# A change to a kernel

A Trainium2 kernel in raw Bass. Each change is traced through the code before it is run; then its result is given, and at the end why.

## The inputs

The reference program's inputs, by name, type and shape:

~~~text
L0_attn_x: float32 [8, 512, 256]
L0_attn_w_kv_down: float32 [256, 64]
L0_attn_w_kv_up_k: float32 [64, 256]
L0_attn_w_kv_up_v: float32 [64, 256]
L0_attn_w_q_down: float32 [256, 128]
L0_attn_w_q_up: float32 [128, 256]
L0_attn_w_k_rope: float32 [256, 16]
L0_attn_w_q_rope: float32 [256, 16]
L0_attn_w_out: float32 [256, 256]
L0_ffn_W1: float32 [1024, 256]
L0_ffn_W2: float32 [256, 1024]
L0_ffn_W3: float32 [1024, 256]
L0_c: float32 [8, 256]
L0_wmod: float32 [256, 1536]
~~~

## The kernel

This version passes the check below. Parts that the changes do not touch are left out, as marked.

~~~python
import concourse.bass as bass
from concourse import mybir
from contextlib import ExitStack
def adaln_block(nc, x_in, first_in, wmod, wq_in, wb_in, w1t, w3t, w2t, trig_in, hada_in, out):
    f32 = mybir.dt.float32
    f32r = mybir.dt.float32r
    ALU = mybir.AluOpType
    ACT = mybir.ActivationFunctionType
    AX = mybir.AxisListType
    P = 128
    B, S, D = x_in.shape
    TT = S // P
    DT = D // P
    HD = trig_in.shape[0] // 4
    HEADS = D // HD
    LAT = P - trig_in.shape[0]
    HID = w1t.shape[1]
    HT = HID // P
    J = 4
    NG = HEADS // J
    STEPS = NG * TT
    LEAD = 6
    PART = 2 * HD
    MROW = 3 * PART
    SCALE = float(1.0 / (2 * HD) ** 0.5)
    EPS = 1e-5
    TILES = J * STEPS
    STACK_DMAS = 3 + 6
    LOADED = 16 * STACK_DMAS
    FW = HT * D // S
    MAXB, SCB, PVB, MISC = 0, 3, 6, 7
    GB, UB, OB = 0, 2, 4
    ctx = ExitStack()
    sem = lambda name: ctx.enter_context(nc.semaphore(name))
    sb = lambda name, shape, dt=f32: ctx.enter_context(nc.sbuf_tensor(name, shape, dt))
    flat = lambda t: t.rearrange("p a s -> p (a s)")
    with ctx:
        ps = ctx.enter_context(nc.psum_tensor("ps", [P, 8, 512], f32))
        inv_dram = nc.dram_tensor("inv_dram", (2 * J, S), f32, kind="Internal").ap()
        gates_dram = nc.dram_tensor("gates_dram", (B, 2 * D), f32, kind="Internal").ap()
# ... lines 41 to 51 left out
        Q_LO, Q_HI, K_HI, K_LO = range(4)
        kv = sb("kv", [P, S], f32r)
        trig = sb("trig", [P, S])
        rope_c, rope_s = trig, sb("rope_s", [PART, S])
# ... lines 56 to 61 left out
        QS = J * S // P
# ... lines 63 to 73 left out
        def layer(*tensors):
            with ExitStack() as region:
                return [region.enter_context(nc.sbuf_tensor(*tensor)) for tensor in tensors]
# ... lines 77 to 86 left out
        _, wmod_sb, wq_raw, wb_raw, _, hid_lo = layer(
            ("places_0_to_2", [P, (NG - 1) * J * 2 * S], f32), ("wmod_sb", [P, DT, 6 * D + 2 * D], f32),
            ("wq_raw", [P, 2 * D], f32), ("wb_raw", [P, 4 * D], f32), ("rest_of_probs", [P, 2 * J * S - 6 * D], f32),
            ("hid_lo", [P, HT, S], f32r))
        first_in_sb, wmod_a, wmod_b, w_in, trig_in_sb = (sem(n) for n in ("first_in_sb", "wmod_a", "wmod_b", "w_in", "trig_in_sb"))
# ... lines 92 to 96 left out
        consts, ones_set = sem("consts"), sem("ones_set")
# ... lines 98 to 102 left out
        pv_done, pv_copied, pv_parted = sem("pv_done"), sem("pv_copied"), sem("pv_parted")
        misc_full, tail_full = sem("misc_full"), sem("tail_full")
        kv_hi_done, kv_lo_done = sem("kv_hi_done"), sem("kv_lo_done")
        rope_mul, rope_added = sem("rope_mul"), sem("rope_added")
# ... lines 107 to 110 left out
        neg_ready, max_loaded = sem("neg_ready"), sem("max_loaded")
# ... lines 112 to 114 left out
        gate_loaded, y_gated_done, x1_done = sem("gate_loaded"), sem("y_gated_done"), sem("x1_done")
# ... lines 116 to 118 left out
        fw_scaled, fw_stage = sem("fw_scaled"), sem("fw_stage")
        gate_full, up_full, silu_done, hid_done = (sem(n) for n in ("gate_full", "up_full", "silu_done", "hid_done"))
# ... lines 121 to 123 left out
        TASKS = [
# ... lines 125 to 130 left out
        FIRST, SECOND = ("ln", "nxt"), ("cur", "ln", "nxt")
        MIDDLE, LAST = ("prev", "cur", "ln", "nxt"), ("prev", "cur", "ln", "ffn")
        class Body:
            def __init__(self, b, kinds, normalised=None):
                self.b, self.kinds = b, kinds
                self.prev, self.cur, self.nxt, self.ffn = (k in kinds for k in ("prev", "cur", "nxt", "ffn"))
                self.normalised = normalised or (b + 2, 0)
                self.tasks = [t for t in TASKS if t[2] in kinds]
            def at(self, step):
                return [t[1] for t in self.tasks if t[0] == step]
            def used(self, name):
                uses = lambda kinds: sum(t[2] in kinds for t in TASKS)
                here = [t[1] for t in self.tasks].index(name)
                if self.kinds == FIRST:
                    return here
                if self.kinds == SECOND:
                    return uses(FIRST) + here
                return self.b * uses(MIDDLE) + (uses(FIRST) + uses(SECOND) - uses(MIDDLE) + here)
# ... lines 149 to 169 left out
        def on(engine, body):
            body(Body(-1, FIRST))
            body(Body(0, SECOND))
            with engine.Fori(1, B - 2) as b:
                body(Body(b, MIDDLE))
            body(Body(B - 2, MIDDLE, (0, 1)))
            body(Body(B - 1, LAST))
        turn = [at % 3 if at < TILES - 1 else 1 for at in range(TILES)]
        ago = [next(d for d in range(1, TILES) if turn[at - d] == turn[at]) for at in range(TILES)]
        def on2(engine, body):
            body(0, True)
            with engine.Fori(1, B - 1) as b:
                body(b, True)
            body(B - 1, False)
        def wait(engine, semaphore, value):
            if not isinstance(value, int) or value > 0:
                engine.wait_ge(semaphore, value)
        def max_at(body, s):
            u = s + LEAD
            if u < STEPS:
                return (body.b, u // TT, u % TT) if body.cur else None
            return (body.b + 1, (u - STEPS) // TT, u % TT) if body.nxt else None
        def terms_of(a, b):
            return ((a[0], b[0]), (a[1], b[0]), (a[0], b[1]))
        transpose_at = lambda first_body: HT - 1 if first_body else 4
        TAIL_OUT_AT = 5
        NORMALISE_AT = 9
        block = ctx.enter_context(nc.Block())
        @block.sync
        def _(sp):
            sp.dma_start(first[:, :], first_in).then_inc(first_in_sb, 16)
            sp.dma_start(x[:, 0, :, :], x_in[0].rearrange("(t p) d -> p t d", p=P)).then_inc(x_first, 16)
            wmod_rows = wmod.rearrange("(t p) n -> p t n", p=P)
            sp.dma_start(wmod_sb[:, :, 0:2 * D], wmod_rows[:, :, 0:2 * D]).then_inc(wmod_a, 16)
            sp.dma_start(wq_raw[:, :], wq_in).then_inc(w_in, 16)
            sp.dma_start(wb_raw[:, :], wb_in).then_inc(w_in, 16)
            sp.dma_start(trig[LAT:P, :], trig_in).then_inc(trig_in_sb, 16)
            sp.dma_start(wmod_sb[:, :, 2 * D:6 * D], wmod_rows[:, :, 2 * D:6 * D]).then_inc(wmod_b, 16)
            sp.dma_start(x[:, 1, :, :], x_in[1].rearrange("(t p) d -> p t d", p=P)).then_inc(x_second, 16)
            def move(to, source, signals):
                sp.dma_start(to.bitcast(f32), source.bitcast(f32)).then_inc(signals, 16)
# ... lines 211 to 227 left out
            def load_max(n, g):
                wait(sp, neg_ready, NG * n + g + 1)
                move(stack[g][MROW:MROW + 1, :, 0, :], neg_max[:, :], max_loaded)
            def part_pv(n, g):
                i, rows = g // 2, slice(J * HD * (g % 2), J * HD * (g % 2 + 1))
                wait(sp, pv_copied, NG * n + g + 1)
                if g == 2:
                    wait(sp, attn_lo_done, DT * n)
                sp.dma_start(attn[rows, i, :], pv_sb[0:P:2, :]).then_inc(pv_parted, 16)
                sp.dma_start(sums[:, g % 2, :], pv_sb[1:P:2 * HD, :]).then_inc(pv_parted, 16)
            def spread_inverses(n, i):
                wait(sp, recip_done, DT * n + i + 1)
                sp.dma_start(inv_dram.rearrange("(a j) (r q) -> (j r) a q", a=2, q=QS), sums[:, :, :]).then_inc(inv_sent, 16)
                wait(sp, inv_sent, 16 * (DT * n + i + 1))
                sp.dma_start(inv[:, i, :], inv_dram.rearrange("h (o s) -> h o s", o=1)
                             .to_broadcast([2 * J, HD, S])).then_inc(inv_loaded, 16)
            def load_gate(row, which):
                sp.dma_start(gate_now[:, :], gates_dram[row, which * D:(which + 1) * D]
                             .rearrange("(o d) -> o d", o=1).to_broadcast([P, D])).then_inc(gate_loaded, 16)
            def body(k):
                if k.prev:
                    wait(sp, y_gated_done, 2 * (k.b - 1))
                    part_pv(k.b - 1, NG - 1)
                    load_gate(k.b - 1, 0)
                if k.cur:
                    load_stack(k.b, NG - 1, k.prev)
                    load_max(k.b, 1)
                if k.prev:
                    spread_inverses(k.b - 1, 1)
                if k.ffn:
                    sp.wait_ge(stack_loaded[NG - 1], LOADED * B)
                    sp.dma_start(w3_raw[:, :, :], w3t.rearrange("(t p) h -> p t h", p=P)).then_inc(w_loaded[1], 16)
                    sp.dma_start(w1_raw[:, :, :], w1t.rearrange("(t p) h -> p t h", p=P)).then_inc(w_loaded[0], 16)
                if k.cur:
                    part_pv(k.b, 0)
                    load_max(k.b, 2)
                if k.ffn:
                    sp.wait_ge(sc_full, TILES * k.b + J * TT)
                    sp.dma_start(w2_raw[:, :, :], w2t.rearrange("(t p) d -> p t d", p=P)).then_inc(w_loaded[2], 16)
                if k.nxt:
                    load_stack(k.b + 1, 0, k.cur)
                if k.cur:
                    part_pv(k.b, 1)
                if k.nxt:
                    load_stack(k.b + 1, 1, k.cur)
                if k.cur:
                    load_max(k.b, 3)
                    spread_inverses(k.b, 0)
                if k.nxt:
                    load_stack(k.b + 1, 2, k.cur)
                if k.cur:
                    part_pv(k.b, 2)
                    wait(sp, attn_lo_done, DT * k.b + 1)
                if k.nxt:
                    load_max(k.b + 1, 0)
                if not k.cur:
                    sp.wait_ge(gate_sb, 1)
                    sp.dma_start(gates_dram, gate_row).then_inc(gates_sent, 16)
                    for b in range(2, B):
                        sp.dma_start(x[:, b, :, :], x_in[b].rearrange("(t p) d -> p t d", p=P)).then_inc(x_rest, 16)
                    sp.dma_start(hada[:, :], hada_in).then_inc(x_rest, 16)
                    sp.wait_ge(gates_sent, 16)
# ... lines 290 to 302 left out
        def _(pe):
            def modulation(bank, chunks):
                for i, chunk in enumerate(chunks):
                    for t in range(DT):
                        col = chunk * D + t * P
                        for kt in range(DT):
                            last = nc.tensor.matmul(ps[:, bank, (i * DT + t) * B:(i * DT + t + 1) * B],
                                                    wmod_sb[:, kt, col:col + P], silu_ct[:, kt, :],
                                                    start=kt == 0, stop=kt == DT - 1)
                last.then_inc(mod_psum, 1)
# ... lines 313 to 317 left out
                last = nc.tensor.matmul(ps[:, PVB, t * D:(t + 1) * D], wq_raw[:, t * P:(t + 1) * P],
                                        wq_raw[:, D:2 * D], start=True, stop=True)
            last.then_inc(wq_psum, 1)
            def later_modulation():
                pe.wait_ge(wmod_b, 16)
                modulation(SCB, (3, 4))
                for i, chunk in enumerate((2, 5)):
                    for kt in range(DT):
                        last = nc.tensor.matmul(ps[0:B, SCB + 1, i * D:(i + 1) * D], silu_ct[:, kt, :],
                                                wmod_sb[:, kt, chunk * D:(chunk + 1) * D],
                                                start=kt == 0, stop=kt == DT - 1)
                last.then_inc(gate_psum, 1)
            def product(dst, pairs, n_terms, start=True):
                for i, (a, b) in enumerate(pairs):
                    last = nc.tensor.matmul(dst, a, b, start=start and i == 0, stop=i == n_terms - 1)
                return last
            def transposed(bank, n):
                for t in range(TT):
                    last = nc.tensor.transpose(ps[:, bank, t * P:(t + 1) * P], xn[:, t, n * P:(n + 1) * P], ident)
                return last
            def project_out(bank, n):
                for i in range(2):
                    tokens = slice((2 * n + i) * P, (2 * n + i + 1) * P)
                    pairs = [(a[:, kt, tokens], w[:, 2 + kt, :])
                             for a, w in terms_of((attn_hi, attn_lo), (wb_hi, wb_lo)) for kt in range(DT)]
                    last = product(ps[:, bank, i * D:(i + 1) * D], pairs, len(pairs))
                return last
            def prob_v(b, s):
                pg, pt = divmod(s, TT)
                wait(pe, exp_done, TILES * b + J * (s + 1))
                if pt == 0:
                    wait(pe, v_ready, NG * b + pg + 1)
                    wait(pe, pv_copied, NG * b + pg)
                for j in range(J):
                    last = nc.tensor.matmul(ps[2 * HD * j:2 * HD * (j + 1), PVB, :],
                                            v_ones[:, pt, J * pg + j, :, :].rearrange("p d o -> p (d o)"),
                                            probs[:, s % 2, j, :], start=pt == 0, stop=pt == TT - 1)
                last.then_inc(pv_done, 1)
# ... lines 356 to 396 left out
            def body(k):
                if k.kinds == SECOND:
                    pe.wait_ge(ones_set, NG)
                    pe.wait_ge(consts, 2)
                    pe.wait_ge(mod_sb, 4)
                    pe.wait_ge(gate_sb, 1)
                for s in range(STEPS):
                    g, kt = divmod(s, TT)
                    ahead = max_at(k, s)
                    if k.kinds == FIRST and s == 0:
                        pe.wait_ge(mod_sb, 2)
                    if k.kinds == FIRST and s == 3:
                        pe.wait_ge(w_hi_done, 3)
                        pe.wait_ge(w_lo_done, 2)
                        pe.wait_ge(wq_lo_done, 1)
                    if k.kinds == FIRST and s == STEPS - LEAD:
                        later_modulation()
                    def max_tile(j):
                        n, mg, qt = ahead
                        if qt == 0 and j == 0:
                            wait(pe, stack_loaded[mg], LOADED * (n + 1))
                        at = J * (TT * mg + qt) + j
                        tile = TILES * n + at
                        wait(pe, max_free, tile + (1 - ago[at]))
                        nc.tensor.matmul(ps[:, MAXB + turn[at], :], stack[mg][0:MROW, j, 0, qt * P:(qt + 1) * P],
                                         stack[mg][0:MROW, j, 1, :], start=True, stop=True).then_inc(max_full, 1)
                    def score_tile(j):
                        if kt == 0 and j == 0:
                            wait(pe, max_loaded, 16 * (NG * k.b + g + 1))
                        at = J * s + j
                        wait(pe, exp_done, TILES * k.b + (at + 1 - ago[at]))
                        nc.tensor.matmul(ps[:, SCB + turn[at], :], stack[g][0:MROW + 1, j, 1, kt * P:(kt + 1) * P],
                                         stack[g][0:MROW + 1, j, 0, :], start=True, stop=True).then_inc(sc_full, 1)
                    for half in (0, 2):
                        for j in (half, half + 1):
                            if ahead:
                                max_tile(j)
                            if k.cur:
                                score_tile(j)
                        for name in k.at(s) if half == 0 else ():
                            task(k, name)
                        if half == 0 and s > 0 and k.cur:
                            prob_v(k.b, s - 1)
                        if half == 0 and s == 0 and k.prev:
                            prob_v(k.b - 1, STEPS - 1)
            on(pe, body)
            def body2(b, nxt):
                n = b + B
                wait(pe, h_hi_done, DT * (n + 1))
                wait(pe, h_lo_done, DT * (n + 1))
                first_body = isinstance(b, int) and b == 0
                for m in range(HT):
                    cols = slice(m * P, (m + 1) * P)
                    for bank, full, read, (w_hi, w_lo), split in (
                            (GB, gate_full, silu_done, (w1_hi, w1_lo), w1_split),
                            (UB, up_full, hid_done, (w3_hi, w3_lo), w3_split)):
                        if first_body and m == 0:
                            pe.wait_ge(split, DT)
                        wait(pe, read, HT * b + m - 1)
                        pairs = [(w[:, kt, cols], h[:, kt, :])
                                 for w, h in terms_of((w_hi, w_lo), (h_hi, h_lo)) for kt in range(DT)]
                        product(ps[:, bank + m % 2, :], pairs, len(pairs)).then_inc(full, 1)
                        if first_body and m == 0 and bank == GB:
                            prob_v(B - 1, STEPS - 1)
                    if first_body and m == TAIL_OUT_AT:
                        pe.wait_ge(attn_lo_done, DT * B)
                        pe.wait_ge(fw_scaled, FW)
                        pe.wait_ge(pv_copied, NG * B)
                        for i, bank in enumerate((MISC, PVB)):
                            project_out(bank, i).then_inc(tail_full, 1)
                    if m == transpose_at(first_body) and nxt:
                        wait(pe, out_free, TT * b)
                        wait(pe, xn_done, 2 * (n + 2))
                        for t2 in range(DT):
                            transposed(OB + t2, t2).then_inc(t_full, 1)
                if first_body:
                    pe.wait_ge(y_gated_done, 2 * B)
                    pe.wait_ge(w2_split, DT)
                wait(pe, h_ready, DT * (n + 2) if nxt else DT * (n + 1))
                wait(pe, out_free, TT * b)
                for m in range(HT):
                    wait(pe, hid_hi_done, HT * b + m + 1)
                    wait(pe, hid_lo_done, HT * b + m + 1)
                    for t in range(TT):
                        rows = slice(t * P, (t + 1) * P)
                        for i, (h, w) in enumerate(terms_of((hid_hi, hid_lo), (w2_hi, w2_lo))):
                            last = nc.tensor.matmul(ps[:, OB + t, 0:D], h[:, m, rows], w[:, m, :],
                                                    start=m == 0 and i == 0, stop=m == HT - 1 and i == 2)
                        if m == HT - 1:
                            last.then_inc(out_full, 1)
            on2(pe, body2)
        @block.scalar
        def _(act):
# ... lines 490 to 494 left out
            act.wait_ge(wq_psum, 1)
            nc.scalar.copy(flat(wq_hi[:, :, :]), ps[:, PVB, :]).then_inc(w_hi_done, 1)
            def modulate(n, i, bank):
                if i == 0:
                    wait(act, mod_copied, n + 1)
                nc.scalar.activation(h_raw[:, i, :], ps[:, bank, :], ACT.Identity,
                                     scale=mod_now[:, 2 + i:3 + i], bias=mod_now[:, i:i + 1]).then_inc(h_ready, 1)
            def h_hi_part(n, i):
                wait(act, h_ready, DT * n + i + 1)
                nc.scalar.copy(h_hi[:, i, :], h_raw[:, i, :]).then_inc(h_hi_done, 1)
            def copy_pv(n, g):
                wait(act, pv_done, STEPS * n + TT * (g + 1))
                wait(act, pv_parted, 32 * (NG * n + g))
                nc.scalar.copy(pv_sb[:, :], ps[:, PVB, :]).then_inc(pv_copied, 1)
            def attn_hi_part(n, i):
                wait(act, norm_done, DT * n + i + 1)
                wait(act, y_gated_done, 2 * n)
                nc.scalar.copy(attn_hi[:, i, :], attn[:, i, :]).then_inc(attn_hi_done, 1)
            def body(k):
                for s in range(STEPS):
                    for j in range(J):
                        if s % TT == 0 and j == J - 1:
                            if s == 0 and k.prev:
                                copy_pv(k.b - 1, NG - 1)
                            elif s and k.cur:
                                copy_pv(k.b, s // TT - 1)
                        if (s, j) == (7, 0) and k.prev:
                            attn_hi_part(k.b - 1, 1)
                        if (s, j) == (13, 2) and k.cur:
                            attn_hi_part(k.b, 0)
                        if j == J // 2:
                            for name in k.at(s):
                                read_task(k, name)
                        if s in (1, 2) and j == 0:
                            h_hi_part(k.b + 1, s - 1)
                        if k.cur:
                            exponentials(k, s, j)
                        if k.ffn and j == J - 1:
                            split_weights(k, s)
            def exponentials(k, s, j):
                wait(act, sc_full, TILES * k.b + J * s + j + 1)
                if j == 0:
                    wait(act, pv_done, STEPS * k.b + s - 1)
                nc.scalar.activation(probs[:, s % 2, j, :], ps[:, SCB + turn[J * s + j], :], ACT.Exp, scale=SCALE).then_inc(exp_done, 1)
            def split_weights(k, s):
                for at, loaded, done, hi, raw, g in ((8, w_loaded[1], w3_hi_done, w3_hi, w3_raw, 1),
                                                     (12, w_loaded[0], w1_hi_done, w1_hi, w1_raw, 2)):
                    if s in (at, at + 1):
                        if s == at:
                            act.wait_ge(loaded, 16)
                            act.wait_ge(sc_full, TILES * k.b + J * TT * (g + 1))
                        nc.scalar.copy(hi[:, s - at, :], raw[:, s - at, :]).then_inc(done, 1)
            def read_task(k, name):
                bank = MISC
                n = int(name[-1]) if name[-1].isdigit() else 0
                if name[:2] == "hT":
                    if n == 0:
                        wait(act, x1_done, 2 * (k.b - 1))
                        wait(act, h_lo_done, DT * (k.b + 1))
                        wait(act, lo_done, 4 * (k.b + 1))
                    wait(act, misc_full, k.used(name) + 1)
                    modulate(k.b + 1, n, bank)
                elif name == "kvrope":
                    wait(act, v_evac, 2 * (k.b + 1))
                    wait(act, misc_full, k.used(name) + 1)
                    nc.scalar.copy(kv[0:LAT, :], ps[0:LAT, bank, :]).then_inc(kv_hi_done, 1)
                elif name[0] in "qk":
                    wait(act, stack_loaded[2 * n + 1], LOADED * (k.b + 1))
                    wait(act, misc_full, k.used(name) + 1)
                    nc.scalar.copy(parts[:, n, Q_HI if name[0] == "q" else K_HI, :], ps[:, bank, :]).then_inc(hi_done, 1)
                elif name[0] == "v":
                    wait(act, v_ready, NG * (k.b + 1))
                    wait(act, misc_full, k.used(name) + 1)
                    nc.scalar.copy(v_new[:, 2 * n:2 * n + 2, :], ps[:, bank, :].rearrange("p (t d) -> p t d", t=2)).then_inc(v_evac, 1)
                elif name[:4] == "maxT":
                    nb = k.b + 1 if n == 0 else k.b
                    wait(act, max_loaded, 16 * (NG * nb + n))
                    wait(act, misc_full, k.used(name) + 1)
                    nc.scalar.activation(neg_max[:, :], ps[0:J, bank, :], ACT.Copy, scale=-1.0).then_inc(neg_ready, 1)
                elif name[:2] == "fw":
                    wait(act, misc_full, k.used(name) + 1)
                    nc.scalar.activation(w2_mix[:, :, :].rearrange("p t d -> p (t d)")[:, n * S:(n + 1) * S],
                                         ps[:, bank, :], ACT.Copy, scale=float(HID ** -0.5)).then_inc(fw_scaled, 1)
            on(act, body)
            copy_pv(B - 1, NG - 1)
            def body2(b, nxt):
                first_body = isinstance(b, int) and b == 0
                for m in range(HT + 1):
                    if m < HT:
                        wait(act, gate_full, HT * b + m + 1)
                        wait(act, hid_done, HT * b + m - 1)
                        nc.scalar.activation(silu_sb[:, m % 2, :], ps[:, GB + m % 2, :], ACT.Silu).then_inc(silu_done, 1)
                    if m >= 1:
                        wait(act, hid_done, HT * b + m)
                        nc.scalar.copy(hid_hi[:, m - 1, :], hid[:, (m - 1) % 2, :]).then_inc(hid_hi_done, 1)
                    if first_body and m == TAIL_OUT_AT - 1:
                        attn_hi_part(B - 1, 1)
                    if first_body and m in (5, 6):
                        half = slice((m - 5) * HT // 2, (m - 4) * HT // 2)
                        act.wait_ge(fw_stage, 6)
                        nc.scalar.copy(w2_hi[:, half, :], w2_raw[:, half, :]).then_inc(w2_hi_done, 1)
                    if m == transpose_at(first_body) + 1 and nxt:
                        n = b + (B + 1)
                        if first_body:
                            act.wait_ge(x1_done, 2 * B)
                        else:
                            act.wait_ge(res_done, TT * b)
                        for i in range(DT):
                            wait(act, t_full, DT * b + i + 1)
                            modulate(n, i, OB + i)
                if nxt:
                    n = b + (B + 1)
                    wait(act, up_full, HT * b + HT)
                    for i in range(DT):
                        h_hi_part(n, i)
            on2(act, body2)
        @block.vector
        def _(dve):
            def statistics(n, at, t):
                nc.vector.bn_stats(stats[:, t, :], x[:, at, t, :]).then_inc(stats_done, 1)
            def aggregates(n, n_mod=None):
                wait(dve, stats_done, TT * (n + 1))
                if n_mod is not None:
                    at, part = n_mod
                    nc.vector.tensor_copy(mod_now[:, :], mod_t[:, at, 4 * part:4 * part + 4]).then_inc(mod_copied, 1)
                for t in range(TT):
                    nc.vector.bn_aggr(mean_var[:, t, :], stats[:, t, :]).then_inc(aggr_done, 1)
            nc.vector.memset(eps_c[:, :], EPS)
            nc.vector.memset(half_c[:, :], -0.5).then_inc(consts, 1)
            for g in range(2):
                nc.vector.memset(stack[g][MROW:MROW + 1, :, 1, :].bitcast(f32), 1.0).then_inc(ones_set, 1)
            dve.wait_ge(x_first, 16)
            for t in range(TT):
                statistics(0, 0, t)
            aggregates(0)
            def modulation(half, bank):
                dve.wait_ge(mod_psum, half + 1)
                modp = ps[:, bank, 0:4 * B].rearrange("p (i b) -> p b i", b=B)
                for i in range(2):
                    nc.vector.tensor_scalar(mod_t[:, :, 4 * half + 2 * i:4 * half + 2 * i + 2], modp[:, :, 2 * i:2 * i + 2],
                                            float(i), None, ALU.add).then_inc(mod_sb, 1)
            modulation(0, MISC)
            dve.wait_ge(mod_sb, 2)
            nc.vector.tensor_copy(mod_now[:, :], mod_t[:, 0, 0:4]).then_inc(mod_copied, 1)
            dve.wait_ge(rstd_done, 1)
            for t in range(TT):
                last = nc.vector.tensor_scalar(xn[:, t, :], x[:, 0, t, :], mean_var[:, t, 0:1],
                                               rstd[:, t:t + 1], ALU.subtract, ALU.mult)
                if t % 2:
                    last.then_inc(xn_done, 1)
            dve.wait_ge(w_hi_done, 3)
            nc.vector.tensor_tensor(flat(wq_lo[:, :, :]), ps[:, PVB, :], flat(wq_hi[:, :, :]).bitcast(f32), ALU.subtract).then_inc(wq_lo_done, 1)
            def later_modulation():
                modulation(1, SCB)
                dve.wait_ge(gate_psum, 1)
                gate_in = ps[0:B, SCB + 1, :]
                nc.vector.tensor_scalar(gate_sign, gate_in, 0.0, 2.0, ALU.is_ge, ALU.mult).then_inc(gate_step, 1)
                dve.wait_ge(gate_step, 1)
                nc.vector.tensor_scalar(gate_sign, gate_sign, -1.0, None, ALU.add).then_inc(gate_step, 1)
                dve.wait_ge(gate_step, 2)
                nc.vector.tensor_tensor(gate_row, gate_in, gate_sign, ALU.mult).then_inc(gate_step, 1)
                dve.wait_ge(gate_step, 3)
                nc.vector.scalar_tensor_tensor(out=gate_row, in0=gate_row, scalar=0.25, in1=gate_sign,
                                               op0=ALU.max, op1=ALU.mult).then_inc(gate_sb, 1)
                for g in (2, 3):
                    nc.vector.memset(stack[g][MROW:MROW + 1, :, 1, :].bitcast(f32), 1.0).then_inc(ones_set, 1)
            def layer_norm(n, at, part, s, j):
                if s == 0:
                    if j == 0:
                        wait(dve, h_ready, DT * n)
                    statistics(n, at, j)
                elif s == 1 and j == 0:
                    aggregates(n, (at, part))
            def invert_sums(n, i):
                wait(dve, pv_parted, 32 * (NG * n + 2 * i + 2))
                nc.vector.reciprocal(sums[:, :, :], sums[:, :, :]).then_inc(recip_done, 1)
            def normalise_attn(n, i):
                wait(dve, inv_loaded, 16 * (DT * n + i + 1))
                nc.vector.tensor_tensor(attn[:, i, :], attn[:, i, :], inv[:, i, :], ALU.mult).then_inc(norm_done, 1)
            def gate_attn(n, i, bank):
                if i == 0:
                    wait(dve, gate_loaded, 16 * (n + 1))
                ga = gate_now[:, :].rearrange("p (o d) -> p o d", o=1).to_broadcast([P, 2, D])
                nc.vector.tensor_tensor(y_gated[:, 2 * i:2 * i + 2, :], ps[:, bank, :].rearrange("p (t d) -> p t d", t=2),
                                        ga, ALU.mult).then_inc(y_gated_done, 1)
            def body(k):
                for s in range(STEPS):
                    if k.kinds == FIRST and s == STEPS - LEAD:
                        later_modulation()
                    for j in range(J):
                        if j == J // 2:
                            for name in k.at(s):
                                read_task(k, name)
                        if k.nxt and (s, j) in ((3, 3), (4, 0)):
                            read_kvrope(k, s)
                        if max_at(k, s):
                            reduce_max(*max_at(k, s), j)
                        if k.nxt and s in (NORMALISE_AT, NORMALISE_AT + 1):
                            if (s, j) == (NORMALISE_AT, 0) and k.kinds == FIRST:
                                dve.wait_ge(x_second, 16)
                            if (s, j) == (NORMALISE_AT, 0) and k.kinds == SECOND:
                                dve.wait_ge(x_rest, 16 * (B - 1))
                            layer_norm(k.b + 2, *k.normalised, s - NORMALISE_AT, j)
                        if (s, j) == (2, 0) and k.prev:
                            invert_sums(k.b - 1, 1)
                        if (s, j) == (6, 0) and k.prev:
                            normalise_attn(k.b - 1, 1)
                        if (s, j) == (10, 0) and k.cur:
                            invert_sums(k.b, 0)
                        if (s, j) == (12, 3) and k.cur:
                            normalise_attn(k.b, 0)
                    if k.ffn and s in (13, 14):
                        dve.wait_ge(w1_hi_done, s - 12)
                        nc.vector.tensor_tensor(w1_lo[:, s - 13, :], w1_raw[:, s - 13, :], w1_hi[:, s - 13, :].bitcast(f32), ALU.subtract).then_inc(w1_split, 1)
            def butterfly(stage):
                h = 1 << stage
                src, dst = (w2_mix, w2_raw) if stage % 2 == 0 else (w2_raw, w2_mix)
                a, c = (v[:, :, :].rearrange("p (n two h) d -> p n two (h d)", two=2, h=h) for v in (src, dst))
                dve.wait_ge(*((fw_stage, 2 * stage) if stage else (fw_scaled, FW)))
                nc.vector.tensor_tensor(c[:, :, 0, :], a[:, :, 0, :], a[:, :, 1, :], ALU.add).then_inc(fw_stage, 1)
                nc.vector.tensor_tensor(c[:, :, 1, :], a[:, :, 0, :], a[:, :, 1, :], ALU.subtract).then_inc(fw_stage, 1)
            def reduce_max(n, mg, qt, j):
                at = J * (TT * mg + qt) + j
                wait(dve, max_full, TILES * n + at + 1)
                nc.vector.tensor_reduce(out=maxima[mg % 2][:, qt, j:j + 1], in_=ps[:, MAXB + turn[at], :],
                                        axis=AX.X, op=ALU.max).then_inc(max_free, 1)
            def read_kvrope(k, s):
                bank = MISC
                if s == 3:
                    wait(dve, kv_hi_done, k.b + 2)
                    nc.vector.tensor_tensor(kv[LAT:P, :], ps[0:LAT, bank, :], kv[0:LAT, :].bitcast(f32), ALU.subtract).then_inc(kv_lo_done, 1)
                else:
                    nc.vector.tensor_tensor(rope_s[:, :], ps[LAT + PART:P, bank, :], trig[LAT + PART:P, :], ALU.mult).then_inc(rope_mul, 1)
            def read_task(k, name):
                bank = MISC
                n = int(name[-1]) if name[-1].isdigit() else 0
                if name == "kvrope":
                    wait(dve, rlo_done, k.b + 1)
                    wait(dve, misc_full, k.used(name) + 1)
                    if k.kinds == FIRST:
                        dve.wait_ge(trig_in_sb, 16)
                    nc.vector.tensor_tensor(rope_c[0:PART, :], ps[LAT:LAT + PART, bank, :], trig[LAT:LAT + PART, :], ALU.mult).then_inc(rope_mul, 1)
                elif name[:3] == "out":
                    wait(dve, misc_full, k.used(name) + 1)
                    if n == 0:
                        wait(dve, h_lo_done, DT * (k.b + 2))
                    gate_attn(k.b - 1, n, bank)
                elif name[0] in "qk":
                    order = 2 * n + (name[0] == "k")
                    hi, lo = (parts[:, n, i, :] for i in ((Q_HI, Q_LO) if name[0] == "q" else (K_HI, K_LO)))
                    wait(dve, stack_loaded[2 * n + 1], LOADED * (k.b + 1))
                    wait(dve, hi_done, 4 * (k.b + 1) + order + 1)
                    nc.vector.tensor_tensor(lo, ps[:, bank, :], hi.bitcast(f32), ALU.subtract).then_inc(lo_done, 1)
            on(dve, body)
            def body2(b, nxt):
                first_body = isinstance(b, int) and b == 0
                for m in range(HT + 1):
                    if m < HT:
                        wait(dve, silu_done, HT * b + m + 1)
                        wait(dve, up_full, HT * b + m + 1)
                        wait(dve, hid_lo_done, HT * b + m - 1)
                        nc.vector.tensor_tensor(hid[:, m % 2, :], ps[:, UB + m % 2, :], silu_sb[:, m % 2, :], ALU.mult).then_inc(hid_done, 1)
                    if m >= 1:
                        wait(dve, hid_hi_done, HT * b + m)
                        nc.vector.tensor_tensor(hid_lo[:, m - 1, :], hid[:, (m - 1) % 2, :],
                                                hid_hi[:, m - 1, :].bitcast(f32), ALU.subtract).then_inc(hid_lo_done, 1)
                    if first_body and m in (1, 2, 3):
                        butterfly(m - 1)
                    if first_body and m == 1:
                        invert_sums(B - 1, 1)
                    if first_body and m == TAIL_OUT_AT - 1:
                        normalise_attn(B - 1, 1)
                    if first_body and m == TAIL_OUT_AT + 1:
                        for i, bank in enumerate((MISC, PVB)):
                            dve.wait_ge(tail_full, i + 1)
                            gate_attn(B - 1, i, bank)
                    if nxt and m == 0:
                        if not first_body:
                            dve.wait_ge(x1_done, 2 * B)
                        for j in range(TT):
                            layer_norm(b + (B + 1), b + 1, 1, 0, j)
                        layer_norm(b + (B + 1), b + 1, 1, 1, 0)
                for t in range(TT):
                    wait(dve, out_full, TT * b + t + 1)
                    if t == 0:
                        wait(dve, res_done, TT * b)
                        wait(dve, gate_loaded, 16 * (B + b + 1))
                        if nxt:
                            wait(dve, h_lo_done, DT * (b + (B + 2)))
                    nc.vector.tensor_tensor(y_gated[:, t, :], ps[:, OB + t, 0:D], gate_now[:, :], ALU.mult).then_inc(out_free, 1)
            on2(dve, body2)
        @block.gpsimd
        def _(pool):
            nc.gpsimd.memset(v_ones[:, :, :, :, :], 1.0).then_inc(consts, 1)
            pool.wait_ge(consts, 2)
            def deviation(n):
                wait(pool, aggr_done, TT * (n + 1))
                wait(pool, xn_done, 2 * n)
                nc.gpsimd.tensor_tensor(var_eps[:, :], mean_var[:, :, 1], eps_c[:, :], ALU.add).then_inc(eps_added, 1)
                wait(pool, eps_added, n + 1)
                nc.gpsimd.tensor_tensor(rstd[:, :], var_eps[:, :], half_c[:, :], ALU.pow).then_inc(rstd_done, 1)
            def normalise(n, at):
                wait(pool, rstd_done, n + 1)
                for i in range(2):
                    tiles = slice(2 * i, 2 * i + 2)
                    nc.gpsimd.tensor_tensor(xn[:, tiles, :], x[:, at, tiles, :],
                                            mean_var[:, tiles, 0:1].to_broadcast([P, 2, D]), ALU.subtract).then_inc(centred, 1)
                    wait(pool, centred, 2 * (n - 1) + (i + 1))
                    nc.gpsimd.tensor_tensor(xn[:, tiles, :], xn[:, tiles, :],
                                            rstd[:, tiles].rearrange("p (t o) -> p t o", o=1).to_broadcast([P, 2, D]), ALU.mult).then_inc(xn_done, 1)
            def h_lo_parts(n):
                for i in range(DT):
                    wait(pool, h_hi_done, DT * n + i + 1)
                    nc.gpsimd.tensor_tensor(h_lo[:, i, :], h_raw[:, i, :], h_hi[:, i, :].bitcast(f32), ALU.subtract).then_inc(h_lo_done, 1)
            def attn_lo_part(n, i):
                wait(pool, attn_hi_done, DT * n + i + 1)
                wait(pool, y_gated_done, 2 * n)
                nc.gpsimd.tensor_tensor(attn_lo[:, i, :], attn[:, i, :], attn_hi[:, i, :].bitcast(f32), ALU.subtract).then_inc(attn_lo_done, 1)
            def add_attention(n, i):
                wait(pool, y_gated_done, 2 * n + i + 1)
                here = x[:, n, 2 * i:2 * i + 2, :]
                nc.gpsimd.tensor_tensor(here, here, y_gated[:, 2 * i:2 * i + 2, :], ALU.add).then_inc(x1_done, 1)
# ... lines 817 to 820 left out
            def copy_v(n, g, waits):
                wait(pool, v_evac, 2 * (n + 1))
                if waits:
                    wait(pool, pv_done, STEPS * (n - 1) + TT * (g + 1))
                new = v_new[:, :, J * HD * g:J * HD * (g + 1)].rearrange("p t (j d) -> p t j d", j=J)
                place = v_ones[:, :, J * g:J * (g + 1), :, :]
                nc.gpsimd.tensor_tensor(place[:, :, :, :, 0], new, place[:, :, :, :, 1], ALU.mult).then_inc(v_ready, 1)
            def body(k):
                if k.cur:
                    copy_v(k.b, NG - 1, k.prev)
                h_lo_parts(k.b + 1)
                if k.nxt:
                    wait(pool, stack_loaded[NG - 1], LOADED * (k.b + 1))
                    wait(pool, rope_mul, 2 * (k.b + 2))
                    turned = rope_c[0:PART, :]
                    nc.gpsimd.tensor_tensor(r_hi[:, :], turned, rope_s[:, :], ALU.add).then_inc(rhi_done, 1)
                    wait(pool, rhi_done, k.b + 2)
                    nc.gpsimd.tensor_tensor(turned, turned, rope_s[:, :], ALU.add).then_inc(rope_added, 1)
                    wait(pool, rope_added, k.b + 2)
                    nc.gpsimd.tensor_tensor(r_lo[:, :], turned, r_hi[:, :].bitcast(f32), ALU.subtract).then_inc(rlo_done, 1)
                if k.prev:
                    attn_lo_part(k.b - 1, 1)
                if k.nxt:
                    deviation(k.b + 2)
                    normalise(k.b + 2, k.normalised[0])
                if k.ffn:
                    for i in range(DT):
                        pool.wait_ge(w3_hi_done, i + 1)
                        nc.gpsimd.tensor_tensor(w3_lo[:, i, :], w3_raw[:, i, :], w3_hi[:, i, :].bitcast(f32), ALU.subtract).then_inc(w3_split, 1)
                if k.prev:
                    for i in range(2):
                        add_attention(k.b - 1, i)
                if k.cur:
                    attn_lo_part(k.b, 0)
                if k.nxt:
                    for g in range(NG - 1):
                        copy_v(k.b + 1, g, k.cur)
            on(pool, body)
            def body2(b, nxt):
                first_body = isinstance(b, int) and b == 0
                n = b + (B + 1)
                if nxt:
                    deviation(n)
                    normalise(n, b + 1)
                if first_body:
                    attn_lo_part(B - 1, 1)
                    for i in range(2):
                        add_attention(B - 1, i)
                    for i in range(2):
                        pool.wait_ge(w2_hi_done, i + 1)
                        half = slice(i * HT // 2, (i + 1) * HT // 2)
                        nc.gpsimd.tensor_tensor(w2_lo[:, half, :], w2_raw[:, half, :], w2_hi[:, half, :].bitcast(f32), ALU.subtract).then_inc(w2_split, 1)
                if nxt:
                    wait(pool, up_full, HT * b + HT)
                    h_lo_parts(n)
                for t in range(TT):
                    wait(pool, out_free, TT * b + t + 1)
                    here = x[:, b, t, :]
                    nc.gpsimd.tensor_tensor(here, here, y_gated[:, t, :], ALU.add).then_inc(res_done, 1)
            on2(pool, body2)
def kernel(**inputs):
# ... lines 882 to 885 left out
    S, HD = arr["L0_attn_x"].shape[1], arr["L0_attn_w_k_rope"].shape[1]
# ... lines 887 to 892 left out
    sign = np.tile(np.array([-1.0, 1.0], np.float32), HD // 2)[:, None]
# ... lines 894 to 897 left out
    J = 4
# ... lines 899 to 917 left out
    for name, a in data.items():
        a = np.ascontiguousarray(a)
        arrays[name] = a
        args.append(nc.dram_tensor(name, a.shape, mybir.dt.from_np(a.dtype), kind="ExternalInput").ap())
    args.append(nc.dram_tensor("out", data["x_in"].shape, mybir.dt.float32, kind="ExternalOutput").ap())
# ... lines 923 to 925 left out
~~~

## The check

Each version is built for the chip and then run in the instruction-level simulator with its race detector on. The run must end, and the outputs must be finite and agree with the reference within bounds. A version can fail by a data race, a semaphore race, a deadlock, NaN or inf, wrong values, a read of memory that it has not written, or a refusal by the build. The simulator fills memory that was never written with NaN and refuses most reads of bytes that still belong to an earlier tile. The race detector takes semaphore waits and drains, with what follows from them, as order. Queue order serves between TensorE's matmuls and transposes, except in the row-tile case below; on another engine it does not order a compute instruction's write after an earlier compute instruction's read, whatever the distance. It also counts as data races, when nothing orders them, two engines on one PSUM bank and 32-partition quadrant, reads included; two matmuls from different row tiles of one tiling mode into one bank and quadrant; and two Pool instructions in which different Q7 cores both read or both write the same 16 partitions, the cores being counted from each operand's start partition. A wait on an engine's compute instruction covers its earlier compute instructions. Most reads of SBUF or PSUM bytes last written under another tensor's name are refused, padding included.

## Change 1, to the kernel above

~~~diff
--- before.py
+++ after.py
@@ -192,8 +192,8 @@
         def terms_of(a, b):
             return ((a[0], b[0]), (a[1], b[0]), (a[0], b[1]))
         transpose_at = lambda first_body: HT - 1 if first_body else 4
-        TAIL_OUT_AT = 5
-        NORMALISE_AT = 9
+        TAIL_OUT_AT = HT - 1
+        NORMALISE_AT = [(7, 0), (7, 2), (8, 0), (8, 2), (9, 0)]
         block = ctx.enter_context(nc.Block())
         @block.sync
         def _(sp):
@@ -321,6 +321,7 @@
             def later_modulation():
                 pe.wait_ge(wmod_b, 16)
                 modulation(SCB, (3, 4))
+            def raw_gates():
                 for i, chunk in enumerate((2, 5)):
                     for kt in range(DT):
                         last = nc.tensor.matmul(ps[0:B, SCB + 1, i * D:(i + 1) * D], silu_ct[:, kt, :],
@@ -409,8 +410,10 @@
                         pe.wait_ge(w_hi_done, 3)
                         pe.wait_ge(w_lo_done, 2)
                         pe.wait_ge(wq_lo_done, 1)
-                    if k.kinds == FIRST and s == STEPS - LEAD:
+                    if k.kinds == FIRST and s == 2:
                         later_modulation()
+                    if k.kinds == FIRST and s == 5:
+                        raw_gates()
                     def max_tile(j):
                         n, mg, qt = ahead
                         if qt == 0 and j == 0:
@@ -442,6 +445,10 @@
             on(pe, body)
             def body2(b, nxt):
                 n = b + B
+                if isinstance(b, int) and b == 0:
+                    pe.wait_ge(neg_ready, NG * B)
+                else:
+                    pe.wait_ge(y_gated_done, 2 * B)
                 wait(pe, h_hi_done, DT * (n + 1))
                 wait(pe, h_lo_done, DT * (n + 1))
                 first_body = isinstance(b, int) and b == 0
@@ -460,9 +467,9 @@
                             prob_v(B - 1, STEPS - 1)
                     if first_body and m == TAIL_OUT_AT:
                         pe.wait_ge(attn_lo_done, DT * B)
-                        pe.wait_ge(fw_scaled, FW)
-                        pe.wait_ge(pv_copied, NG * B)
-                        for i, bank in enumerate((MISC, PVB)):
+                        pe.wait_ge(silu_done, HT - 1)
+                        pe.wait_ge(hid_done, HT - 1)
+                        for i, bank in enumerate((GB, UB)):
                             project_out(bank, i).then_inc(tail_full, 1)
                     if m == transpose_at(first_body) and nxt:
                         wait(pe, out_free, TT * b)
@@ -470,7 +477,6 @@
                         for t2 in range(DT):
                             transposed(OB + t2, t2).then_inc(t_full, 1)
                 if first_body:
-                    pe.wait_ge(y_gated_done, 2 * B)
                     pe.wait_ge(w2_split, DT)
                 wait(pe, h_ready, DT * (n + 2) if nxt else DT * (n + 1))
                 wait(pe, out_free, TT * b)
@@ -587,7 +593,7 @@
                     if m >= 1:
                         wait(act, hid_done, HT * b + m)
                         nc.scalar.copy(hid_hi[:, m - 1, :], hid[:, (m - 1) % 2, :]).then_inc(hid_hi_done, 1)
-                    if first_body and m == TAIL_OUT_AT - 1:
+                    if first_body and m == 4:
                         attn_hi_part(B - 1, 1)
                     if first_body and m in (5, 6):
                         half = slice((m - 5) * HT // 2, (m - 4) * HT // 2)
@@ -644,8 +650,9 @@
                     last.then_inc(xn_done, 1)
             dve.wait_ge(w_hi_done, 3)
             nc.vector.tensor_tensor(flat(wq_lo[:, :, :]), ps[:, PVB, :], flat(wq_hi[:, :, :]).bitcast(f32), ALU.subtract).then_inc(wq_lo_done, 1)
-            def later_modulation():
-                modulation(1, SCB)
+            for g in (2, 3):
+                nc.vector.memset(stack[g][MROW:MROW + 1, :, 1, :].bitcast(f32), 1.0).then_inc(ones_set, 1)
+            def guarded_gates():
                 dve.wait_ge(gate_psum, 1)
                 gate_in = ps[0:B, SCB + 1, :]
                 nc.vector.tensor_scalar(gate_sign, gate_in, 0.0, 2.0, ALU.is_ge, ALU.mult).then_inc(gate_step, 1)
@@ -656,14 +663,12 @@
                 dve.wait_ge(gate_step, 3)
                 nc.vector.scalar_tensor_tensor(out=gate_row, in0=gate_row, scalar=0.25, in1=gate_sign,
                                                op0=ALU.max, op1=ALU.mult).then_inc(gate_sb, 1)
-                for g in (2, 3):
-                    nc.vector.memset(stack[g][MROW:MROW + 1, :, 1, :].bitcast(f32), 1.0).then_inc(ones_set, 1)
-            def layer_norm(n, at, part, s, j):
-                if s == 0:
-                    if j == 0:
+            def layer_norm(n, at, part, t):
+                if t < TT:
+                    if t == 0:
                         wait(dve, h_ready, DT * n)
-                    statistics(n, at, j)
-                elif s == 1 and j == 0:
+                    statistics(n, at, t)
+                else:
                     aggregates(n, (at, part))
             def invert_sums(n, i):
                 wait(dve, pv_parted, 32 * (NG * n + 2 * i + 2))
@@ -679,22 +684,23 @@
                                         ga, ALU.mult).then_inc(y_gated_done, 1)
             def body(k):
                 for s in range(STEPS):
-                    if k.kinds == FIRST and s == STEPS - LEAD:
-                        later_modulation()
+                    if k.kinds == FIRST and s == 2:
+                        modulation(1, SCB)
+                    if k.kinds == FIRST and s == 9:
+                        guarded_gates()
                     for j in range(J):
                         if j == J // 2:
                             for name in k.at(s):
                                 read_task(k, name)
-                        if k.nxt and (s, j) in ((3, 3), (4, 0)):
-                            read_kvrope(k, s)
                         if max_at(k, s):
                             reduce_max(*max_at(k, s), j)
-                        if k.nxt and s in (NORMALISE_AT, NORMALISE_AT + 1):
-                            if (s, j) == (NORMALISE_AT, 0) and k.kinds == FIRST:
+                        if k.nxt and (s, j) in NORMALISE_AT:
+                            t = NORMALISE_AT.index((s, j))
+                            if t == 0 and k.kinds == FIRST:
                                 dve.wait_ge(x_second, 16)
-                            if (s, j) == (NORMALISE_AT, 0) and k.kinds == SECOND:
+                            if t == 0 and k.kinds == SECOND:
                                 dve.wait_ge(x_rest, 16 * (B - 1))
-                            layer_norm(k.b + 2, *k.normalised, s - NORMALISE_AT, j)
+                            layer_norm(k.b + 2, *k.normalised, t)
                         if (s, j) == (2, 0) and k.prev:
                             invert_sums(k.b - 1, 1)
                         if (s, j) == (6, 0) and k.prev:
@@ -718,13 +724,6 @@
                 wait(dve, max_full, TILES * n + at + 1)
                 nc.vector.tensor_reduce(out=maxima[mg % 2][:, qt, j:j + 1], in_=ps[:, MAXB + turn[at], :],
                                         axis=AX.X, op=ALU.max).then_inc(max_free, 1)
-            def read_kvrope(k, s):
-                bank = MISC
-                if s == 3:
-                    wait(dve, kv_hi_done, k.b + 2)
-                    nc.vector.tensor_tensor(kv[LAT:P, :], ps[0:LAT, bank, :], kv[0:LAT, :].bitcast(f32), ALU.subtract).then_inc(kv_lo_done, 1)
-                else:
-                    nc.vector.tensor_tensor(rope_s[:, :], ps[LAT + PART:P, bank, :], trig[LAT + PART:P, :], ALU.mult).then_inc(rope_mul, 1)
             def read_task(k, name):
                 bank = MISC
                 n = int(name[-1]) if name[-1].isdigit() else 0
@@ -734,6 +733,9 @@
                     if k.kinds == FIRST:
                         dve.wait_ge(trig_in_sb, 16)
                     nc.vector.tensor_tensor(rope_c[0:PART, :], ps[LAT:LAT + PART, bank, :], trig[LAT:LAT + PART, :], ALU.mult).then_inc(rope_mul, 1)
+                    wait(dve, kv_hi_done, k.b + 2)
+                    nc.vector.tensor_tensor(kv[LAT:P, :], ps[0:LAT, bank, :], kv[0:LAT, :].bitcast(f32), ALU.subtract).then_inc(kv_lo_done, 1)
+                    nc.vector.tensor_tensor(rope_s[:, :], ps[LAT + PART:P, bank, :], trig[LAT + PART:P, :], ALU.mult).then_inc(rope_mul, 1)
                 elif name[:3] == "out":
                     wait(dve, misc_full, k.used(name) + 1)
                     if n == 0:
@@ -762,18 +764,17 @@
                         butterfly(m - 1)
                     if first_body and m == 1:
                         invert_sums(B - 1, 1)
-                    if first_body and m == TAIL_OUT_AT - 1:
+                    if first_body and m == 4:
                         normalise_attn(B - 1, 1)
                     if first_body and m == TAIL_OUT_AT + 1:
-                        for i, bank in enumerate((MISC, PVB)):
+                        for i, bank in enumerate((GB, UB)):
                             dve.wait_ge(tail_full, i + 1)
                             gate_attn(B - 1, i, bank)
                     if nxt and m == 0:
                         if not first_body:
                             dve.wait_ge(x1_done, 2 * B)
-                        for j in range(TT):
-                            layer_norm(b + (B + 1), b + 1, 1, 0, j)
-                        layer_norm(b + (B + 1), b + 1, 1, 1, 0)
+                        for t in range(TT + 1):
+                            layer_norm(b + (B + 1), b + 1, 1, t)
                 for t in range(TT):
                     wait(dve, out_full, TT * b + t + 1)
                     if t == 0:
@@ -865,11 +866,11 @@
                 if first_body:
                     attn_lo_part(B - 1, 1)
                     for i in range(2):
-                        add_attention(B - 1, i)
-                    for i in range(2):
                         pool.wait_ge(w2_hi_done, i + 1)
                         half = slice(i * HT // 2, (i + 1) * HT // 2)
                         nc.gpsimd.tensor_tensor(w2_lo[:, half, :], w2_raw[:, half, :], w2_hi[:, half, :].bitcast(f32), ALU.subtract).then_inc(w2_split, 1)
+                    for i in range(2):
+                        add_attention(B - 1, i)
                 if nxt:
                     wait(pool, up_full, HT * b + HT)
                     h_lo_parts(n)
~~~

### Trace

1. The hunks, in order.
- Constants: `TAIL_OUT_AT` goes from 5 to `HT - 1`; `NORMALISE_AT` becomes five (s, j) pairs.
- PE `later_modulation` is split: bank `SCB` (3) at FIRST step 2, `raw_gates` into bank `SCB + 1` (4) at step 5.
- PE `body2` head: new waits on `neg_ready` (first body) and `y_gated_done` (later bodies).
- PE tail projection: banks `GB`, `UB` (0, 2) instead of `MISC`, `PVB` (7, 6); waits on `silu_done`, `hid_done` replace `fw_scaled`, `pv_copied`.
- PE: `pe.wait_ge(y_gated_done, 2 * B)` before the output matmuls is removed.
- ACT: `attn_hi_part(B - 1, 1)` stays at m = 4.
- DVE: memsets of `stack[2]`, `stack[3]` move to the preamble; `modulation(1, SCB)` at step 2, `guarded_gates` at step 9.
- DVE: `layer_norm` is re-indexed by t; `read_kvrope` is folded into `read_task("kvrope")`.
- DVE `body2`: `gate_attn` for the tail at m = `HT`, banks 0 and 2.
- Pool `body2`: `add_attention(B - 1, i)` moves behind the `w2_lo` split.

2. Sizes. `ps[:, PVB, t * D:(t + 1) * D]` fills a 512-column bank with DT pieces, so D = 256, DT = 2. Four tiles of `xn` give TT = 4, S = 512. `2 * J` heads give NG... `ones_set` counts four stacks, so NG = 4, STEPS = 16 and `STEPS - LEAD` = 10. Three butterfly stages give HT = 8, so `TAIL_OUT_AT` = 7.

3. The moved memsets. They write `stack[g][MROW:MROW + 1, :, 1, :]` for g = 2, 3. In the passing code only g = 0, 1 were set in the preamble; g = 2, 3 were set after `modulation(1, SCB)` and `dve.wait_ge(gate_psum, 1)`, that is after every PE read of `wmod_sb`. Do these stacks share bytes with `wmod_sb`?
- The printed `layer` call begins with `places_0_to_2`, `(NG - 1) * J * 2 * S` = 12288 floats = 49152 bytes, three places of `J * 2 * S` = 4096 floats.
- `wmod_sb` is `[P, DT, 8 * D]` = 4096 floats, bytes 49152 to 65535 of the region: exactly a fourth stack-sized place.
- `wq_raw`, `wb_raw` and `rest_of_probs` add up to `2 * J * S`, the size of `probs`.
- The allocation of `stack` is left out. The sizes and names point to the fourth place, `stack[3]`, lying over `wmod_sb`; `stack[2]` would lie in `places_0_to_2`.

4. Byte map of place 3. A stack is `[.., J, 2, S]`, so slice `[:, j, 1, :]` is floats `j * 1024 + 512` to `j * 1024 + 1023`. In `wmod_sb` a row kt starts at `kt * 2048` and holds 1536 loaded columns plus 512 of padding.
- j = 0: floats 512 to 1023, kt 0, columns 512 to 1023, chunks 2 and 3.
- j = 1: floats 1536 to 2047, padding of kt 0.
- j = 2: floats 2560 to 3071, kt 1, chunks 2 and 3.
- j = 3: padding of kt 1.
So the memset of `stack[3]` writes, on partition `MROW`, chunks 2 and 3 of both kt. Chunks 0 and 1, loaded under `wmod_a`, are untouched.

5. Who else touches those bytes? `sp.dma_start(wmod_sb[:, :, 2 * D:6 * D], ...).then_inc(wmod_b, 16)` writes columns 512 to 1535 on all 128 partitions. PE reads chunk 3 in `modulation(SCB, (3, 4))` at step 2 and chunk 2 in `raw_gates` at step 5. Is the memset ordered with that DMA? DVE's waits ahead of it are `x_first`, `stats_done`, `mod_psum` 1, `mod_sb` 2, `rstd_done` 1 and `w_hi_done` 3. These follow from `first_in_sb`, `wmod_a`, `w_in` and `x_first`. The only printed wait on `wmod_b` is inside `later_modulation`, now at step 2, after the memset in any chain. `w_in` was issued before the `wmod_b` DMA and says nothing about it; the Trainium skill, "DMA: Bandwidth & Descriptors", states that only the full completion count of a DMA orders it. Two writes to the same bytes stand unordered: a data race in the preamble.

6. The same bytes, by schedule. If the DMA lands first, the memset rewrites the row under the name of the stack, and the matmul `wmod_sb[:, kt, col:col + P]` at step 2 reads bytes last written under another name. If the memset lands first, the DMA overwrites the ones row, and `score_tile` for g = 3 reads `stack[3][0:MROW + 1, j, 1, ...]` last written as `wmod_sb`. In both schedules the second write meets the unordered first one before either read.

7. PSUM banks 3 and 4 in FIRST. `score_tile` runs only `if k.cur`, and FIRST has no "cur", so both banks are free. `dve.wait_ge(mod_psum, half + 1)` covers the read of bank 3, `gate_psum` 1 the read of bank 4. SECOND opens with `pe.wait_ge(mod_sb, 4)` and `pe.wait_ge(gate_sb, 1)`, which guard the reuse.

8. Earlier statistics. At (7, 0) `wait(dve, h_ready, DT * n)` with n = b + 2 needs both hT tasks of this body; `h_hi_part(k.b + 1, ..)` at steps 1 and 2 places them by step 2. In SECOND, `x_rest` comes from the end of SP's FIRST body behind `gate_sb` 1, raised at FIRST step 9; no cycle. In `Body(B - 2, MIDDLE, (0, 1))` sample 0 was updated many bodies before. The five pairs give four `statistics` and one `aggregates`, so the counts are unchanged.

9. The folded kvrope read. `rope_mul` still rises by 2 per body. The new `wait(dve, kv_hi_done, k.b + 2)` sits at the task's step; ACT's copy waits on `v_evac` and `misc_full`, neither on a later DVE instruction. DVE reads `ps[0:LAT]` only after ACT's copy of those quadrants, and `ps[LAT:LAT + PART]` lies in other partitions. The release of the bank is in `bank_read`, left out.

10. Tail banks. At m = 7 gate uses bank 1 and up bank 3; banks 0 and 2 were last used at m = 6. `silu_done` 7 covers ACT's read of bank 0, `hid_done` 7 DVE's read of bank 2. DVE reads them after `tail_full` 1 and 2, and the next body's m = 0 is held by `pe.wait_ge(y_gated_done, 2 * B)`. Sound.

11. The removed `y_gated_done` wait. Output matmuls write banks 4 to 7. Bank 6 was last read by `copy_pv(B - 1, NG - 1)`, which precedes all of ACT's `body2`; `hid_hi_done` covers it, and the `fw` reads of bank 7 likewise. Banks 4 and 5 are covered by `h_ready`.

12. `y_gated` reuse. DVE's final loop overwrites `y_gated` right after `gate_attn(B - 1, ..)` at m = 8, while Pool's `add_attention(B - 1, i)` reads it. `wait(dve, h_lo_done, DT * (b + (B + 2)))` follows `h_lo_parts(n)`, which stands after `add_attention` on Pool, so that wait covers it. ACT's `act.wait_ge(x1_done, 2 * B)` at m = 8 needs `w2_hi_done` (ACT m = 5, 6) and `y_gated_done` (DVE m = 8, needing `hid_hi_done` 8, issued before that wait). No cycle.

13. Weighing. Steps 7 to 12 close. The fault met first is the memset of `stack[3]` in the preamble against the `wmod_b` DMA, unordered on every schedule, given the overlay that the printed sizes indicate. A refused read under the wrong name would come later, at step 2 or at the first g = 3 scores. The forecast is a data race, with a refused read as second candidate.

Verdict before the run: it fails with a data race (chance of passing: 6 in 100).

### Result

The version failed with a data race.

~~~text
RaceCondition: Single-core race (core 0)
WRITE(stack3) without proper synchronization with prior op WRITE(wmod_sb) that updates wmod_b to 16, but this WRITE only waited on wmod_b >= 0. The prior op is SDMA packets on HWDGE queue of SP (qSPDynamicHW) engines 0,1,2,3,4,5,6,7,8,9,10,11,12,13,14,15 (#6 on engine 0).
Prior Instruction I-58 :  SP DMACopy out=[dt.float32@wmod_sb_set+512:[[4096, 128], [2048, 2], [1, 1024]]] in=[dt.float32@wmod_set+512:[[1536, 128], [196608, 2], [1, 1024]]] queue=qSPDynamicHW mode=Copy oob_is_err=True cce_op=AluOpType.bypass single_packet=False ant_dge_precooked=True  update:S[wmod_b]+=16
Current Instruction I-4671 : DVE Memset out=[dt.float32@stack3_set+393728:[[4096, 1], [1024, 4], [1, 512]]] mode=Const constant=1065353216  update:S[ones_set]++1
~~~

## Trying a fix

Step 5 found this fault: I-4671, DVE's `Memset` of `stack3`, meets I-58, SP's DMA of `wmod_sb` columns 512 to 1535, with `wmod_b` only >= 0. The memset must follow that DMA and PE's reads; `gate_psum` 1 in `guarded_gates` covers both. `stack[2]` can stay.

~~~diff
--- before.py
+++ after.py
@@ -651,6 +651,5 @@
             dve.wait_ge(w_hi_done, 3)
             nc.vector.tensor_tensor(flat(wq_lo[:, :, :]), ps[:, PVB, :], flat(wq_hi[:, :, :]).bitcast(f32), ALU.subtract).then_inc(wq_lo_done, 1)
-            for g in (2, 3):
-                nc.vector.memset(stack[g][MROW:MROW + 1, :, 1, :].bitcast(f32), 1.0).then_inc(ones_set, 1)
+            nc.vector.memset(stack[2][MROW:MROW + 1, :, 1, :].bitcast(f32), 1.0).then_inc(ones_set, 1)
             def guarded_gates():
                 dve.wait_ge(gate_psum, 1)
@@ -664,4 +663,5 @@
                 nc.vector.scalar_tensor_tensor(out=gate_row, in0=gate_row, scalar=0.25, in1=gate_sign,
                                                op0=ALU.max, op1=ALU.mult).then_inc(gate_sb, 1)
+                nc.vector.memset(stack[3][MROW:MROW + 1, :, 1, :].bitcast(f32), 1.0).then_inc(ones_set, 1)
             def layer_norm(n, at, part, t):
                 if t < TT:
~~~

DVE now writes the ones row of `stack[3]` after `gate_psum` 1, which PE raises after its wait on `wmod_b` 16 and its last read of `wmod_sb`. `ones_set` still reaches 4 before SECOND's scores, and no new wait can form a cycle. What remains open is a fault hidden by the first: left-out overlays of `stack[2]`, or of `w2_lo`, which Pool now writes before the tail additions. A pass is more likely than not. Chance of passing: 70 in 100.

The patched version passed the check.

The pass confirms that `gate_psum` 1 orders the `stack[3]` memset behind the `wmod_b` DMA and PE's printed reads of `wmod_sb`; the patched version was not run on a chip. The patch cures the fault. It gives up only the preamble place of that one memset. The pass also answers, for the check, the forecast's open point about left-out overlays of `stack[2]` and `w2_lo`.

## Why change 1 failed

The deciding rule is from the Trainium skill, "DMA: Bandwidth & Descriptors": only a DMA's full completion count says that its data has landed. Before the change the memset stood behind `dve.wait_ge(gate_psum, 1)`, raised by matmuls issued after `pe.wait_ge(wmod_b, 16)`.

A chip could be harmed in either order (not run): DMA last replaces part of the ones row that `score_tile` reads; memset last, but ahead of PE's reads, puts 1.0 into chunks 2 and 3 of the weights on that partition.

The trace in hindsight. Step 5 decided it. Step 2 begins from `2 * J` heads, which is wrong, and drops it. Partition 96 is `MROW` = 6 × HD, so HD = 16, there are 16 heads and NG = 4, as the step then concludes. Step 3 inferred the overlay from the sizes in the `layer` call, the allocation of `stack` being left out; the message confirms it, with a row of 4096 floats for both tensors and offsets that agree with step 4. Steps 5 and 6 are too sure in placing PE's step 2 after the memset: no printed wait of PE ensures that. PE may take its `wmod_b` wait and read the weights of step 2 first. The race stands all the same, because no wait of DVE ahead of the memset follows the DMA. The patched version leaves the `stack[2]` memset in the preamble and passes, so for the check it does not conflict with that DMA. Step 2 inferred HT = 8 from the butterfly stages, and step 9 left the bank release to `bank_read`, a name that no printed line shows; the patched version keeps those lines unchanged.

To carry over. When a write such as a memset is moved earlier in a kernel whose SBUF tensors are overlaid, find which other tensor holds those bytes before it and check that the new position is still ordered after both that tensor's last write, for a DMA its full completion count, and its last reader.
